# A change to a kernel

A Trainium2 kernel in Tile. Each change is traced through the code before it is run; then its result is given, and at the end why.

## The inputs

The reference program's inputs, by name, type and shape:

~~~text
x: float32 [8, 256, 1024]
itok_B_0_23: int32 [8]
itok_B_2_6: int32 [8]
itok_B_4_50: int32 [8]
itok_B_3_7: int32 [8]
L0_cond_W: float32 [1024, 1024]
L0_cond_b: float32 [1024]
L0_cond_lora_As: float32 [32, 1024, 16]
L0_cond_lora_Bs: float32 [32, 16, 1024]
L1_cond_W_gate: float32 [2752, 1024]
L1_cond_W_up: float32 [2752, 1024]
L1_cond_W_down: float32 [1024, 2752]
L1_cond_A_gate: float32 [1, 16, 16, 1024]
L1_cond_B_gate: float32 [1, 16, 2752, 16]
L1_cond_A_up: float32 [1, 16, 16, 1024]
L1_cond_B_up: float32 [1, 16, 2752, 16]
L1_cond_A_down: float32 [1, 16, 16, 2752]
L1_cond_B_down: float32 [1, 16, 1024, 16]
L2_cond_A: float32 [64, 1024, 16]
L2_cond_B: float32 [64, 16, 1024]
L3_cond_A: float32 [8, 1024, 16]
L3_cond_B: float32 [8, 16, 1024]
~~~

## The kernel

This version passes the check below. Parts that the changes do not touch are left out, as marked.

~~~python
from collections import defaultdict, deque
from contextlib import ExitStack
import concourse.bass as bass
import concourse.tile as tile
from concourse import mybir
from concourse._compat import with_exitstack
F32 = mybir.dt.float32
I32 = mybir.dt.int32
AF = mybir.ActivationFunctionType
ALU = mybir.AluOpType
P = 128
D = 1024
NC = D // P
HC = NC // 2
NB = 8
S = 256
R = 16
SLOTS1 = 16
SLOTS2 = 64
TB = 1024
BB = TB // S
NBLK = NB * S // TB
NN = TB // 512
F = 2752
FC = 21
FR = F - FC * P
GROUPS = ((0, 4), (4, 8), (8, 12), (12, 16), (16, 20), (20, 21))
REST = len(GROUPS) - 1
KQ = 4
PLACE = {1: 0, 2: 1, 5: 2, 6: 3, 7: 4, 3: 5, 4: 6}
SLOT = {1: 0, 3: 1, 2: 2, 5: 3, 6: 4, 7: 5, 4: 6}
ORDER = (1, 2, 3, 5, 6, 7, 4)
HPLACE = {1: 0, 2: 1, 3: 2, 5: 3, 6: 4, 7: 5, 4: 6}
WPLACE = {5: 0, 6: 1, 7: 2, 3: 3}
SHARE = {1: 1.1, 2: 0.8, 3: 1.1, 5: 0.7, 6: 0.3, 7: 0.3, 4: 0.8}
SHARE_REST = {1: 0.5, 2: 0.3, 3: 0.5, 5: 0.3, 6: 0.2, 7: 0.2, 4: 0.3}
BIG = 2048
NBIG = 22
@with_exitstack
def kernel_body(
    ctx: ExitStack,
    tc: tile.TileContext,
    xT: bass.AP,
    tok0: bass.AP,
    tok1: bass.AP,
    tok2: bass.AP,
    tok3: bass.AP,
    w0: bass.AP,
    b0: bass.AP,
    a0: bass.AP,
    bb0: bass.AP,
    wgu: list,
    wrem: bass.AP,
    wd2: bass.AP,
    wd: list,
    wrest: bass.AP,
    ag: bass.AP,
    au: bass.AP,
    ad: list,
    bgu: list,
    bd: bass.AP,
    a23: bass.AP,
    a2s: bass.AP,
    bb2: bass.AP,
    bb3: bass.AP,
    outT: bass.AP,
):
    nc = tc.nc
    const = ctx.enter_context(tc.tile_pool(name="const", bufs=1))
    upool = ctx.enter_context(tc.tile_pool(name="u", bufs=NBIG))
    apool = ctx.enter_context(tc.tile_pool(name="a", bufs=5))
    adpool = ctx.enter_context(tc.tile_pool(name="ad", bufs=2))
    bpool = ctx.enter_context(tc.tile_pool(name="b", bufs=1))
    bgpool = ctx.enter_context(tc.tile_pool(name="bg", bufs=2))
    tpool = ctx.enter_context(tc.tile_pool(name="t", bufs=2))
    dram = ctx.enter_context(tc.tile_pool(name="dram", bufs=1, space=bass.MemoryType.DRAM))
    ps_a = ctx.enter_context(tc.tile_pool(name="ps_a", bufs=2, space=bass.MemoryType.PSUM))
    ps_b = ctx.enter_context(tc.tile_pool(name="ps_b", bufs=1, space=bass.MemoryType.PSUM))
    ps_c = ctx.enter_context(tc.tile_pool(name="ps_c", bufs=1, space=bass.MemoryType.PSUM))
    ps_l = ctx.enter_context(tc.tile_pool(name="ps_l", bufs=4, space=bass.MemoryType.PSUM))
    def big(name):
        return upool.tile([P, BIG], F32, tag="u", name=name)
    def bank(pool, name):
        return pool.tile([P, 512], F32, tag=pool.name, name=name)
    ids = const.tile([P, 4, NB], I32, tag="ids", name="ids")
    for j, tok in enumerate((tok0, tok1, tok2, tok3)):
        nc.scalar.dma_start(out=ids[:, j, :], in_=tok[None, :].to_broadcast([P, NB]))
    part = const.tile([P, 1], I32, tag="part", name="part")
    nc.gpsimd.iota(part, pattern=[[0, 1]], base=0, channel_multiplier=1)
    part_f = const.tile([P, 1], F32, tag="part_f", name="part_f")
    nc.vector.tensor_copy(part_f, part)
    rank = const.tile([P, 1], I32, tag="rank", name="rank")
    nc.vector.tensor_single_scalar(rank, part, R - 1, op=ALU.bitwise_and)
    rank_f = const.tile([P, 1], F32, tag="rank_f", name="rank_f")
    nc.vector.tensor_copy(rank_f, rank)
    odd = const.tile([P, 1], I32, tag="odd", name="odd")
    nc.vector.tensor_single_scalar(odd, part, R, op=ALU.bitwise_and)
    odd_f = const.tile([P, 1], F32, tag="odd_f", name="odd_f")
    nc.vector.tensor_copy(odd_f, odd)
    nc.vector.tensor_scalar_mul(odd_f, odd_f, 1.0 / R)
    even_f = const.tile([P, 1], F32, tag="even_f", name="even_f")
    nc.vector.tensor_scalar(even_f, odd_f, -1.0, 1.0, op0=ALU.mult, op1=ALU.add)
    mask = const.tile([P, 512], F32, tag="mask", name="mask")
    nc.vector.memset(mask, 1.0)
    nc.vector.tensor_scalar_mul(mask[:, :S], mask[:, :S], even_f)
    nc.vector.tensor_scalar_mul(mask[:, S:], mask[:, S:], odd_f)
    off_a = const.tile([P, 4, NB], I32, tag="off_a", name="off_a")
    nc.vector.tensor_scalar(off_a, ids, float(P), part_f, op0=ALU.mult, op1=ALU.add)
    pairs = ids.rearrange("p l (k q) -> p l k q", q=2)
    sel = const.tile([P, 4, NBLK * NN], I32, tag="sel", name="sel")
    nc.vector.tensor_sub(sel, pairs[:, :, :, 1], pairs[:, :, :, 0])
    nc.vector.scalar_tensor_tensor(
        sel, sel, odd_f, pairs[:, :, :, 0], op0=ALU.mult, op1=ALU.add
    )
    off_b = const.tile([P, 4, NBLK], I32, tag="off_b", name="off_b")
    sel_v = sel.rearrange("p l (k n) -> p l k n", n=NN)
    for r in range(4):
        rows = slice(32 * r, 32 * r + 32)
        nc.vector.tensor_copy(off_b[rows], sel_v[rows, :, :, r // 2])
    nc.vector.tensor_scalar(off_b, off_b, float(R), rank_f, op0=ALU.mult, op1=ALU.add)
    off_d = const.tile([P, NBLK], I32, tag="off_d", name="off_d")
    for r in range(4):
        rows = slice(32 * r, 32 * r + 32)
        nc.vector.tensor_copy(off_d[rows], sel_v[rows, 1, :, r % 2])
    nc.vector.tensor_scalar(off_d, off_d, float(R), rank_f, op0=ALU.mult, op1=ALU.add)
    off_23 = const.tile([P, NBLK], I32, tag="off_23", name="off_23")
    for r in range(4):
        rows = slice(32 * r, 32 * r + 32)
        nc.vector.tensor_copy(off_23[rows], sel_v[rows, 2 + r % 2, :, r // 2])
    nc.vector.tensor_scalar(off_23, off_23, float(R), rank_f, op0=ALU.mult, op1=ALU.add)
    for r in (1, 3):
        rows = slice(32 * r, 32 * r + 32)
        nc.vector.tensor_single_scalar(off_23[rows], off_23[rows], float(SLOTS2 * R), op=ALU.add)
    bias = const.tile([P, NC], F32, tag="bias", name="bias")
    nc.scalar.dma_start(out=bias, in_=b0)
    quad_f = const.tile([P, 1], F32, tag="quad_f", name="quad_f")
    for r in range(4):
        nc.vector.memset(quad_f[32 * r : 32 * r + 32], float(r))
    row_f = const.tile([P, 1], F32, tag="row_f", name="row_f")
    nc.vector.scalar_tensor_tensor(
        row_f, rank_f, 4.0, quad_f, op0=ALU.mult, op1=ALU.add
    )
    off_gx = const.tile([P, NBLK, 2, NN], I32, tag="off_gx", name="off_gx")
    for g in range(2):
# ... lines 145 to 149 left out
    )
    def gather(t, table, off):
        nc.gpsimd.indirect_dma_start(
            out=t,
            out_offset=None,
            in_=table,
            in_offset=bass.IndirectOffsetOnAxis(ap=off, axis=0),
        )
    def gather_a(table, layer, blk, name, pool=apool, tag="a", width=NC * R):
        t = pool.tile([P, BB * width], F32, tag=tag, name=name)
        t = t[:, : BB * table.shape[1]].rearrange("p (b w) -> p b w", b=BB)
        for q in range(BB):
            b = blk * BB + q
            gather(t[:, q, :], table, off_a[:, layer, b : b + 1])
        return t
    def gather_b(table, off, name):
        t = bpool.tile([P, D], F32, tag="b", name=name)
        gather(t, table, off)
        return t
    def rank_out(ps, scale, name):
        t = tpool.tile([P, 512], F32, tag="t", name=name)
        nc.vector.scalar_tensor_tensor(t, ps, scale, mask, op0=ALU.mult, op1=ALU.mult)
        return t
    def shrink_into(ps, r, a, chunks, c, n, src, start, stop):
        v = a.rearrange("p b (r c) -> p (b r) c", c=chunks)[:, 2 * n * R : 2 * (n + 1) * R, c]
        nc.tensor.matmul(
            ps[32 * r : 32 * r + 32, :], v, src, start=start, stop=stop, skip_group_check=True
        )
    def shrink(a, src, scale, name):
        ps = bank(ps_l, name)
        for c in range(HC):
            for r in range(4):
                k = (r % 2) * HC + c
                shrink_into(ps, r, a, NC, k, r // 2, src[k][r // 2], c == 0, c == HC - 1)
        return rank_out(ps, scale, f"{name}_s")
    def expand(ps, b, i, t, lo, hi, start=False):
        nc.tensor.matmul(
            ps,
            b[lo:hi, i * P : (i + 1) * P],
            t[lo:hi, :],
            start=start,
            stop=True,
            skip_group_check=True,
        )
    def copy(dst, src, scale=1.0):
        nc.scalar.activation(dst, src, AF.Identity, scale=scale)
    units = []
    pending = []
    beside = deque()
    class Unit:
        def __init__(self, name, emit, share):
            self.name, self.emit, self.share = name, emit, share
            self.ahead = []
            units.append(self)
        def before(self, k, slot, f):
            self.ahead.append((k, slot, f))
        def at(self, slot, f):
            self.ahead.append((0, slot, f))
    ready = set()
    def queue(key, *items):
        beside.extend(items)
        beside.append((0, lambda: ready.add(key)))
    def need(key):
        while key not in ready:
            beside.popleft()[1]()
    def in_turn(*sums):
        items = []
        for i, (start, first, second) in enumerate(sums):
            if i == 0:
                items.append((0, start))
            items.append((1.4, first))
            if i + 1 < len(sums):
                items.append((0, sums[i + 1][0]))
            items.append((1.4, second))
        return items
# ... lines 225 to 227 left out
        def start():
            held.append(like(bank(ps_l, f"{name}_1")))
            copy(held[0], b12)
        def first():
            (p1,) = held
            sub(t3, b22, p1)
            sub(p1, p1, b11)
        def second():
            (p1,) = held
            p2 = like(bank(ps_l, f"{name}_2"))
            sub(p2, b22, p1)
            copy(t1, p1)
            copy(t2, p2)
            sub(t4, b21, p2)
        return start, first, second
    def flush():
        while pending:
            pending.pop(0)()
    def weight_sums(engine, a11, a12, a21, a22, s):
        w = a11.shape[-1]
        s2, s3, s4 = (s[:, j * w : (j + 1) * w] for j in range(3))
        engine.tensor_sub(s3, a11, a21)
        engine.tensor_add(a21, a21, a22)
        engine.tensor_sub(s2, a21, a11)
        engine.tensor_sub(s4, a12, s2)
        return {1: a11, 2: a12, 3: s4, 4: a22, 5: a21, 6: s2, 7: s3}
    def product(ps, w, moving, j, start=False):
        for k, (v, m) in enumerate(zip(w, moving)):
            nc.tensor.matmul(
                ps,
                v[j],
                m[j],
                start=start and k == 0,
                stop=k == len(moving) - 1,
                skip_group_check=True,
            )
    class Quads:
        deep = 2
        columns = (1, 0)
# ... lines 267 to 284 left out
        ENDS = {2: (0, 0, "E"), 6: (0, 1, "Z"), 7: (1, 1, "Y"), 4: (1, 0, "X")}
        KEY = {1: "B11", 2: "B21", 3: "B22", 5: "B12", 6: "B11", 7: "T3", 4: "B21"}
        def load(self, key):
            t = big(f"w_{self.name}_{key}")[:, : self.nq * 1024]
            self.raw[key] = t
            self.load_raw(key, t)
        def load_tok(self, s):
            i = ORDER[s]
            self.tok[i] = []
            for kk in range(2):
                need((self.blk, PLACE[i], kk))
                t = big(f"tk_{self.name}_{s}_{kk}")[:, : 7 * S]
                nc.sync.dma_start(out=t, in_=toks[self.blk][PLACE[i], kk])
                self.tok[i].append(t)
        def weights(self, i):
            return self.raw[self.KEY[i]].rearrange("p (q s m) -> p q s m", q=self.nq, s=4)
        def outer(self, out, a, b, op):
            if out not in self.raw:
                self.raw[out] = big(f"w_{self.name}_{out}")[:, : self.nq * 1024]
            f = nc.gpsimd.tensor_sub if op == "sub" else nc.gpsimd.tensor_add
            for q in range(self.nq):
                c = slice(q * 1024, (q + 1) * 1024)
                f(self.raw[out][:, c], self.raw[a][:, c], self.raw[b][:, c])
        def inner_sums(self, s):
            i = ORDER[s]
            w = self.weights(i)
            t = big(f"sw_{self.name}_{s}")[:, : self.nq * 1024]
            t = t.rearrange("p (s q m) -> p s q m", s=4, q=self.nq)
            m11, m12, m21, m22 = (w[:, :, j, :] for j in range(4))
            s1, s2, s3, s4 = (t[:, j] for j in range(4))
            nc.gpsimd.tensor_add(s1, m21, m22)
            nc.gpsimd.tensor_sub(s2, s1, m11)
            nc.gpsimd.tensor_sub(s3, m11, m21)
            nc.gpsimd.tensor_sub(s4, m12, s2)
            self.sums[i] = {1: m11, 2: m12, 3: s4, 4: m22, 5: s1, 6: s2, 7: s3}
        def result(self, key):
            t = big(f"c_{self.name}_{key}")[:, : self.nq * 1024]
            self.c[key] = t.rearrange("p (q i j t) -> p q i j t", q=self.nq, i=2, j=2)
        def operands(self, i):
            w, tok = self.sums.pop(i), self.tok.pop(i)
            return (
                lambda j, q, kk: w[j][:, q, kk * P : (kk + 1) * P],
                lambda j, kk: tok[kk][:, SLOT[j] * S : (SLOT[j] + 1) * S],
            )
        def step(self, s, at):
# ... lines 330 to 332 left out
            def half(pool, name):
                t = pool.tile([P, 512], F32, tag=pool.name, name=f"{name}_{n}")
                return t[:, : nq * S].rearrange("p (q t) -> p q t", q=nq)
            def block(ps, j, start=False):
                for q in range(nq):
                    for kk in range(self.deep):
                        nc.tensor.matmul(
                            ps[:, q, :],
                            w(j, q, kk),
                            tok(j, kk),
                            start=start and q == 0 and kk == 0,
                            stop=kk == self.deep - 1,
                            skip_group_check=True,
                        )
# ... lines 347 to 359 left out
            def view(c, r, k):
                return c[:, :, r, self.columns[k], :]
            def first(r, k, ps):
                if old is None:
                    copy(view(out, r, k), ps)
                else:
                    nc.vector.tensor_add(view(out, r, k), view(old, r, k), ps)
            def more(r, k, ps):
                nc.vector.tensor_add(view(out, r, k), view(out, r, k), ps)
                whole(r, k)
            also = {5: ("Z", "Y"), 6: ("Z", "X"), 7: ("Y", "X")}.get(i)
            def whole(r, k):
                if also:
                    a, b = (view(self.c[x], r, k) for x in also)
                    nc.vector.tensor_add(a, a, b)
# ... lines 375 to 398 left out
            def last():
                block(pa, 4)
                first(1, 0, pa)
                whole(1, 0)
                if i in self.ENDS:
                    n, table, key = self.ENDS[i]
                    self.done(n, table, self.c.pop(key))
            pending.append(last)
    class Down(Quads):
        deep = KQ
        columns = (0, 1)
        LIE = {1: (0, 0), 5: (0, 1), 6: (1, 0), 3: (1, 1), 2: (2, 0), 7: (2, 1)}
        def __init__(self, blk, name, done):
            self.blk, self.name, self.nq, self.done = blk, name, 2, done
            self.c, self.w, self.h, self.both = {}, {}, {}, {}
            self.units = []
            for s in range(len(ORDER)):
                u = Unit(f"{name}_{s}", lambda at, s=s: self.step(s, at), 0.7)
                u.before(2, 5, lambda s=s: self.load_first(s))
                u.before(1, 0, lambda s=s: self.load_second(s))
                u.before(1, 1, lambda s=s: self.sum_weights(s))
                u.before(1, 2, lambda s=s: self.sum_tokens(s))
                u.at(0, lambda s=s: need((self.name, s)))
                self.units.append(u)
        def source(self, i, k):
            c = slice(k * 1024, (k + 1) * 1024)
            if i in WPLACE:
                return wsum[WPLACE[i], :, c]
            return wd2[{1: 0, 2: 1, 4: 3}[i], :, c]
        def tiles(self, kind, s, count):
            return [
                big(f"{kind}{j}_{self.name}_{s}").rearrange("p (a c) -> p a c", a=2)
                for j in range(count)
            ]
        def load_first(self, s):
            i = ORDER[s]
            w, h = self.tiles("dw", s, 2), self.tiles("dh", s, 2)
            self.w[s], self.h[s] = w, h
            tok = hk[self.blk][HPLACE[i]]
            nc.sync.dma_start(out=w[0][:, 0], in_=self.source(i, 0))
            nc.sync.dma_start(out=w[0][:, 1], in_=self.source(i, 2))
            nc.sync.dma_start(out=h[0], in_=tok[:, 0:2])
            nc.sync.dma_start(out=h[1][:, 1], in_=tok[:, 3])
        def load_second(self, s):
            i = ORDER[s]
            self.w[s] += self.tiles("dx", s, 1)
            self.h[s] += self.tiles("dk", s, 1)
            both = self.both[s] = self.tiles("db", s, 1)[0]
            nc.sync.dma_start(out=both[:, 1], in_=self.source(i, 3))
            nc.sync.dma_start(out=self.w[s][2][:, 0], in_=self.source(i, 1))
            nc.sync.dma_start(out=self.h[s][2][:, 0], in_=hk[self.blk][HPLACE[i]][:, 2])
        def sum_weights(self, s):
            w = self.w[s]
            a11, a21, a12, a22 = w[0][:, 0], w[0][:, 1], w[2][:, 0], self.both[s][:, 1]
            s2, s4, s3 = w[1][:, 0], w[1][:, 1], w[2][:, 1]
            nc.gpsimd.tensor_sub(s3, a11, a21)
            nc.gpsimd.tensor_add(a21, a21, a22)
            nc.gpsimd.tensor_sub(s2, a21, a11)
            nc.gpsimd.tensor_sub(s4, a12, s2)
# ... lines 458 to 473 left out
            def place(tiles, j, a):
                if j == 4:
                    return both[:, a]
                t, b = self.LIE[j]
                return tiles[t][:, b]
            def weights(j, q, kk):
                return place(w, j, 1).rearrange("p (k q m) -> p k q m", k=KQ, q=2)[:, kk, q]
            def tokens(j, kk):
                return place(h, j, 0).rearrange("p (k t) -> p k t", k=KQ)[:, kk]
            return weights, tokens
    toks = [
        dram.tile([7, 2, P, 7 * S], F32, tag=f"toks{b}", name=f"toks{b}") for b in range(NBLK)
# ... lines 486 to 488 left out
        def add(cost, f):
            items.append((cost, f))
        def outer():
            for n in ("sa", "sb"):
                t[n] = big(f"{n}_{blk}_{kk}").rearrange("p (i c t) -> p i c t", i=2, c=2)
# ... lines 494 to 496 left out
            def start():
                for x in (a, b):
                    held.append(bank(ps_l, f"pq_{blk}_{kk}_{c}_{len(held)}"))
                    copy(held[-1], x[0])
            def first():
                p1, p2 = held
                nc.vector.tensor_sub(t["sb"][:, 0, c], p1, b[0])
                nc.vector.tensor_add(p2, p2, b[1])
            def second():
                p1, p2 = held
                copy(t["sa"][:, 0, c], p2)
                nc.vector.tensor_sub(p1, p2, a[0])
                copy(t["sa"][:, 1, c], p1)
                nc.vector.tensor_sub(t["sb"][:, 1, c], a[1], p1)
# ... lines 511 to 532 left out
            def store():
                nc.sync.dma_start(
                    out=toks[blk][place : place + count, kk, :, 3 * S :].rearrange("i p t -> p i t"),
                    in_=t[n, "t"].rearrange("p i s t -> p i (s t)"),
                )
                ready.update((blk, k, kk) for k in range(place, place + count))
# ... lines 539 to 552 left out
    x1d = [
        dram.tile([NN, 2, P, BIG], F32, tag=f"x1d{b}", name=f"x1d{b}") for b in range(NBLK)
    ]
    hd = [dram.tile([NN, P, BIG], F32, tag=f"hd{b}", name=f"hd{b}") for b in range(NBLK)]
    hk = [
        dram.tile([7, P, 4, KQ * S], F32, tag=f"hk{b}", name=f"hk{b}") for b in range(NBLK)
    ]
    wsum = dram.tile([4, P, 2 * BIG], F32, tag="wsum", name="wsum")
    def sum_down(c):
        t = big(f"wo_{c}").rearrange("p (j c) -> p j c", j=4)
        cols = slice(c * 512, (c + 1) * 512)
        nc.gpsimd.dma_start(out=t, in_=wd2[:, :, cols].rearrange("j p c -> p j c"))
        a11, a12, a21, a22 = (t[:, j] for j in range(4))
        nc.gpsimd.tensor_add(a22, a21, a22)
        nc.gpsimd.tensor_sub(a21, a11, a21)
        nc.gpsimd.tensor_sub(a11, a22, a11)
        nc.gpsimd.tensor_sub(a12, a12, a11)
        for j, x in enumerate((a22, a11, a21, a12)):
            nc.gpsimd.dma_start(out=wsum[j, :, cols], in_=x)
    sts = [{} for _ in range(NBLK)]
    arrival = [c + h for c in range(HC) for h in (0, HC)]
    def layer0(blk):
        st = sts[blk]
        def load_x():
            st["x"] = xs = [[None] * NN for _ in range(NC)]
            t = {}
            for n in range(NN):
                for h in range(2):
                    t[n, h] = big(f"x_{blk}_{n}_{h}").rearrange("p (c t) -> p c t", c=HC)
                for i, k in enumerate(arrival):
                    xs[k][n] = t[n, k // HC][:, k % HC, :]
                    at = blk * TB + n * 512
                    (nc.sync, nc.scalar)[i % 2 if blk == 0 else 0].dma_start(
                        out=xs[k][n], in_=xT[k * P : (k + 1) * P, at : at + 512]
                    )
            st["a0"] = gather_a(a0, 0, blk, f"a0_{blk}")
            st["b0"] = gather_b(bb0, off_b[:, 0, blk : blk + 1], f"b0_{blk}")
        def sum_x(c):
            xs = st["x"]
            t = big(f"xt_{blk}_{c}").rearrange("p (j t) -> p j t", j=4)
            b = xs[c] + xs[c + HC]
            t1, t2, t3, t4 = (t[:, j] for j in range(4))
            nc.vector.tensor_sub(t3, b[3], b[1])
            nc.vector.tensor_sub(t1, b[1], b[0])
            nc.vector.tensor_add(t2, t3, b[0])
            nc.vector.tensor_sub(t4, b[2], t2)
            st.setdefault("xm", {})[c] = {
                1: b[0], 2: b[2], 3: b[3], 4: t[:, 3], 5: t[:, 0], 6: t[:, 1], 7: t[:, 2]
            }
        def x1(k, n):
            key = "x1", n, k % 2
            if key not in st:
                st[key] = big(f"x1_{blk}_{n}_{k % 2}").rearrange(
                    "p (i c t) -> p i c t", i=2, c=2
                )
            return st[key][:, k // HC, (k // 2) % 2, :]
        def load_w(o):
            t = big(f"w0_{blk}_{o}").rearrange("p (j k) -> p j k", j=2)
            for j in range(2):
                nc.sync.dma_start(out=t[:, j], in_=w0[o + j * HC].rearrange("p c m -> p (c m)"))
            st["w", o] = t
        def sum_w(o):
            t = st["w", o]
            a = [t[:, j, h * 512 : (h + 1) * 512] for j in (0, 1) for h in (0, 1)]
            w = weight_sums(nc.vector, *a, big(f"sw0_{blk}_{o}"))
            st["ws", o] = [
                {j: x[:, c * P : (c + 1) * P] for j, x in w.items()} for c in range(HC)
            ]
        def first_shrink():
            st["t0"] = shrink(st["a0"], st["x"], 2.0, f"t0_{blk}")
        def with_bias(k, n, ps):
            nc.vector.scalar_tensor_tensor(
                x1(k, n), ps, bias[:, k : k + 1], st["x"][k][n], op0=ALU.add, op1=ALU.add
            )
        def more(k, n, ps):
            nc.vector.tensor_add(x1(k, n), x1(k, n), ps)
        def finished(kk):
            for n in range(NN):
                nc.sync.dma_start(
                    out=x1d[blk][n, kk], in_=st["x1", n, kk].rearrange("p i c t -> p (i c t)")
                )
            if blk == 0:
                beside.extend(prepare_tokens(blk, kk, [st["x1", n, kk] for n in range(NN)]))
        def plain(o, at):
            p, x = o + HC, st["x"]
            pss = {}
            at(0)
            for n in range(NN):
                for j in (o, p):
                    pss[j, n] = bank((ps_a, ps_l)[n], f"pp_{blk}_{j}_{n}")
                for i, c in enumerate(arrival):
                    for j in (o, p):
                        nc.tensor.matmul(
                            pss[j, n],
                            st["w", o][:, j // HC, c * P : (c + 1) * P],
                            x[c][n],
                            start=i == 0,
                            stop=i == NC - 1,
                        )
            first_shrink()
            for j in (o, p):
                for n in range(NN):
                    expand(pss[j, n], st["b0"], j, st["t0"], 64 * n, 64 * n + 64)
            for j in (o, p):
                for n in range(NN):
                    with_bias(j, n, pss[j, n])
            at(1)
            at(2)
            at(3)
            at(4)
        def job(o, at):
            p = o + HC
            w, moving = st["ws", o], [st["xm"][c] for c in range(HC)]
            n = f"0_{blk}_{o}"
            at(0)
            flush()
            pa, pc = bank(ps_a, f"pa_{n}"), bank(ps_c, f"pc_{n}")
            product(pa, w, moving, 1, True)
            with_bias(o, 0, pa)
            at(1)
            product(pc, w, moving, 5, True)
            with_bias(p, 1, pc)
            at(2)
# ... lines 676 to 682 left out
            at(5)
            pb = bank(ps_b, f"pb_{n}")
            product(pb, w, moving, 2, True)
            at(6)
            product(pa, w, moving, 4)
            pl = bank(ps_l, f"pl_{n}")
            b, t = st["b0"], st["t0"]
            expand(pb, b, o, t, 0, 64)
            expand(pc, b, o, t, 64, 128)
            expand(pa, b, p, t, 0, 64)
            expand(pl, b, p, t, 64, 128, start=True)
            more(o, 0, pb)
            more(o, 1, pc)
            with_bias(p, 0, pa)
            more(p, 1, pl)
            at(7)
        for i, o in enumerate((0, 2, 1, 3)):
            if blk == 0 and i == 0:
                u = Unit("0_plain", lambda at, o=o: plain(o, at), 0)
                u.before(1, 0, lambda o=o: load_w(o))
                u.before(1, 0, load_x)
                for c in range(HC):
                    u.before(1, 0, lambda c=c: sum_x(c))
            else:
                u = Unit(f"0_{blk}_{o}", lambda at, o=o: job(o, at), 1.3)
                u.before(1, 0, lambda o=o: load_w(o))
                u.before(1, 3, lambda o=o: sum_w(o))
                if i == 0:
                    u.before(1, 0, load_x)
                    for c in range(HC):
                        u.before(1, 4 + c // 2, lambda c=c: sum_x(c))
                    u.at(4, first_shrink)
            if i % 2:
                u.at(8, lambda kk=o % 2: finished(kk))
            if blk == 1 and i > 1:
                for c in ((0,), (1, 2))[i - 2]:
                    u.at((6, 0)[i - 2], lambda c=c: sum_down(c))
    def gate_up(blk):
        st = sts[blk]
        st["td"] = [
            const.tile([P, 512], F32, tag=f"td{n}", name=f"td_{blk}_{n}") for n in range(NN)
        ]
        def tables(g):
            b = bgpool.tile([P, 2, NN, P], F32, tag="bg", name=f"bgu_{blk}_{g}")
            for table in range(2):
                for n in range(NN):
                    gather(b[:, table, n], bgu[g], off_gx[:, blk, table, n : n + 1])
            st["bgu", g] = b
            chunks = ad[g].shape[1] // R
            st["ad", g] = (
                gather_a(ad[g], 1, blk, f"ad_{blk}_{g}", pool=adpool, tag="ad", width=4 * R),
                chunks,
            )
        def shrink_hidden(g, n, h):
            a, chunks = st["ad", g]
            ps = bank(ps_l, f"pd_{blk}_{g}_{n}")
            for r in range(len(h)):
                shrink_into(ps, r, a, chunks, r, n, h[r], True, True)
            rows, td = slice(0, 32 * len(h)), st["td"][n]
            if g == REST:
                nc.vector.memset(td, 0.0)
            nc.vector.tensor_add(td[rows], td[rows], ps[rows])
        def expand_gu(table, n, g, r, ps, cols=slice(0, P), outs=slice(0, P)):
            rows = slice(32 * r, 32 * r + 32)
            nc.tensor.matmul(
                ps[outs],
                st["bgu", g][rows, table, n, cols],
                st["t"][rows, table, n, :],
                start=True,
                stop=True,
                skip_group_check=True,
            )
        def job(g):
            held = {}
            def raw(key, t):
                nc.sync.dma_start(out=t, in_=wgu[g][int(key[1]) - 1, int(key[2]) - 1])
# ... lines 759 to 761 left out
                def lora():
                    for r in range(4):
                        lo[r] = bank(ps_l, f"pl_{blk}_{g}_{n}_{table}_{r}")
                        expand_gu(table, n, g, r, lo[r])
# ... lines 766 to 768 left out
                def each(f, *get):
                    for r in range(4):
                        beside.append((0.69, lambda r=r: f(*(x(r) for x in get))))
                def at(t):
                    return lambda r: t[:, r]
                def bank_of(r):
                    return lo[r]
# ... lines 776 to 789 left out
                    def send(place, t, kh):
                        nc.sync.dma_start(
                            out=hk[blk][place, :, :, g * S : (g + 1) * S],
                            in_=t[:, 2 * kh : 2 * kh + 2].rearrange("p r (j t) -> p (r j) t", j=2),
                        )
                    def store():
                        if g == KQ:
                            nc.sync.dma_start(
                                out=hd[blk][n], in_=u.rearrange("p r t -> p (r t)")
                            )
                            return
                        held["h", n] = u
                        for kh in (0, 1) if n == 0 else (1,):
                            send(n + kh, u, kh)
# ... lines 804 to 819 left out
                    def send_sums():
                        send(HPLACE[7], u, 0)
                        send(HPLACE[5], u, 1)
                        send(HPLACE[6], held["h", 0], 0)
                        send(HPLACE[4], held["h", 0], 1)
# ... lines 825 to 833 left out
            def raw(key, t):
                kh, table = int(key[1]) - 1, int(key[2]) - 1
                if table == 0:
                    nc.sync.dma_start(out=t, in_=wrem[kh, 0])
                    return
                nc.sync.dma_start(out=t[:, :512], in_=wrem[kh, 1, :, :512])
                w = t[:, 512:].rearrange("p (c m) -> p c m", m=P)
                for j in range(2):
                    a = st["agu"][j].rearrange("p b (r c) -> p c (b r)", c=NC)
                    nc.scalar.copy(
                        w[:, :, j * BB * R : (j + 1) * BB * R], a[:, kh * HC : (kh + 1) * HC, :]
                    )
# ... lines 846 to 856 left out
                def spread(j):
                    src = slice(64 * j + 32 * n, 64 * j + 32 * n + 32)
                    ps = bank(ps_l, f"pt_{blk}_{n}_{j}")
                    for r in range(4):
                        copy(ps[32 * r : 32 * r + 32], u[src, 1, :], 0.5)
                    nc.vector.tensor_mul(t[:, j, n, :], ps, mask)
                for j in range(2):
                    beside.append((0.69, lambda j=j: spread(j)))
                def lora():
                    for j in range(3):
                        lo.append(bank(ps_l, f"plr_{blk}_{n}_{j}"))
                    expand_gu(0, n, REST, 0, lo[0])
                    expand_gu(1, n, REST, 0, lo[1])
                    for j in range(2):
                        half = slice(FR * j, FR * j + FR)
                        expand_gu(j, n, REST, 1, lo[2], slice(0, FR), half)
                def gates():
                    nc.scalar.activation(lo[0], g[:, 0], AF.Sigmoid)
                    nc.scalar.activation(lo[2][:FR], g[:FR, 1], AF.Sigmoid)
                    copy(u[:FR, 1], g[FR:, 1])
                left = slice(0, FR)
                def hidden():
                    nc.vector.memset(hr[FR:, 1, n], 0.0)
                    shrink_hidden(REST, n, [hr[:, 0, n], hr[:, 1, n]])
                def multiply(to, x, y):
                    beside.append((0.69, lambda: nc.vector.tensor_mul(to(), x(), y())))
# ... lines 883 to 893 left out
            def shrink_tables():
                st["agu"] = [
                    gather_a(t, 1, blk, f"agu_{blk}_{j}") for j, t in enumerate((ag, au))
                ]
# ... lines 898 to 902 left out
    def down_projection(blk):
        st = sts[blk]
        st["x2"] = [[None] * NN for _ in range(NC)]
        x2 = st["x2"]
# ... lines 907 to 918 left out
            def add(k):
                nc.vector.tensor_add(c[:, k], c[:, k], x1[:, k % 2, k // 2])
            queue(("x2", blk, mh, n), *((0.69, lambda k=k: add(k)) for k in range(HC)))
        two = Down(blk, f"d_{blk}", done)
        def load_h():
            st["h"] = []
            for n in range(NN):
                t = big(f"h_{blk}_{n}")
                nc.sync.dma_start(out=t, in_=hd[blk][n])
                st["h"].append(t.rearrange("p (r t) -> p r t", r=4))
# ... lines 929 to 946 left out
        def rank_rows():
            for n in range(NN):
                rows = slice(64 + 32 * n, 96 + 32 * n)
                t = big(f"rr_{blk}_{n}").rearrange("p (r t) -> p r t", r=4)[rows]
                for r in range(4):
                    copy(t[:, r], st["td"][n][32 * r : 32 * r + 32], 0.5)
                nc.vector.tensor_add(t[:, 0:2], t[:, 0:2], t[:, 2:4])
                nc.vector.tensor_add(t[:, 0], t[:, 0], t[:, 1])
                nc.vector.tensor_mul(st["hr"][rows, 1, n], t[:, 0], mask[rows])
        def load_w(o, g):
            if g == REST and o % 2:
                t = st["w", o - 1, g][:, 1024:]
            else:
                t = big(f"wd_{blk}_{g}_{o}")
            k = 1 if g == REST else 2
            nc.sync.dma_start(
                out=t[:, : (2 if g == REST else 4) * k * P],
                in_=wd[g - KQ][o].rearrange("p c m -> p (c m)"),
            )
            if g == REST and o == 0:
                wr = st["wr"] = big(f"wr_{blk}")[:, :D]
                gather(wr, bd, off_d[:, blk : blk + 1])
                nc.sync.dma_start(out=wr[:FR], in_=wrest)
            st["w", o, g] = t
        def sum_w(o, g):
            t, p = st["w", o, g], o + HC
            k = 1 if g == REST else 2
            if g == REST:
                wr = st["wr"]
                a = t[:, :P], wr[:, o * P : (o + 1) * P], t[:, P : 2 * P], wr[:, p * P : (p + 1) * P]
            else:
                a = [t[:, j * 2 * P : (j + 1) * 2 * P] for j in range(4)]
            w = weight_sums(nc.gpsimd, *a, t[:, 4 * k * P :])
            st.setdefault(("wt", o), []).extend(
                {j: x[:, c * P : (c + 1) * P] for j, x in w.items()} for c in range(k)
            )
        def job(o, at):
# ... lines 984 to 986 left out
            def more(k, j, ps):
                nc.vector.tensor_add(x2[k][j], x2[k][j], ps)
            at(0)
            pa, pc = bank(ps_a, f"pa_{n}"), bank(ps_c, f"pc_{n}")
            product(pa, w, moving, 1, True)
            more(o, 0, pa)
            at(1)
            product(pc, w, moving, 5, True)
            more(p, 1, pc)
            at(2)
# ... lines 997 to 1003 left out
            at(5)
            pb = bank(ps_b, f"pb_{n}")
            product(pb, w, moving, 2, True)
            more(o, 0, pb)
            at(6)
# ... lines 1009 to 1011 left out
            def last():
                product(pa, w, moving, 4)
                more(p, 0, pa)
            pending.append(last)
        def tables23():
            st["a23"] = gather_b(a23, off_23[:, blk : blk + 1], f"a23_{blk}")
            st["b2"] = gather_a(bb2, 2, blk, f"bb2_{blk}")
            st["b3"] = gather_a(bb3, 3, blk, f"bb3_{blk}")
            a_s = gather_a(a2s, 2, blk, f"a2s_{blk}")
            v, w = (x.rearrange("p b (r c) -> p (b r) c", c=NC) for x in (a_s, st["b3"]))
            ps = bank(ps_l, f"pba_{blk}")
            for c in range(NC):
                for n in range(NN):
                    both = slice(2 * n * R, 2 * (n + 1) * R)
                    nc.tensor.matmul(
                        ps[64 * n : 64 * n + 32, : 2 * R],
                        v[:, both, c],
                        w[:, both, c],
                        start=c == 0,
                        stop=c == NC - 1,
                    )
            ba = st["ba"] = const.tile([P, P], F32, tag="ba", name=f"ba_{blk}")
            nc.gpsimd.memset(ba, 0.0)
            for n in range(NN):
                rows, at = slice(64 * n, 64 * n + 32), 64 * n + 32
                nc.vector.tensor_scalar_mul(ba[rows, at : at + R], ps[rows, :R], even_f[rows])
                nc.vector.tensor_scalar_mul(
                    ba[rows, at + R : at + 2 * R], ps[rows, R : 2 * R], odd_f[rows]
                )
        def shrink23(chunks):
            for mh in range(2):
                for n in range(NN):
                    need(("x2", blk, mh, n))
            if chunks[0] == 0:
                st["p23"] = bank(ps_l, f"p23_{blk}")
            for c in chunks:
                for r in range(4):
                    shrink_into(
                        st["p23"],
                        r,
                        (st["b2"], st["b3"])[r % 2],
                        NC,
                        c,
                        r // 2,
                        st["x2"][c][r // 2],
                        c == 0,
                        c == NC - 1,
                    )
        def last_layers():
            flush()
            x2 = st["x2"]
            shrink23([HC - 1, NC - 1])
            ps = st["p23"]
            t = rank_out(ps, 1.0, f"t2_{blk}")
            nc.tensor.matmul(ps, st["ba"], t, start=False, stop=True, skip_group_check=True)
            t = rank_out(ps, 1.0, f"t23_{blk}")
            for o in range(NC):
                pss = [bank((ps_l, ps_a)[o % 2], f"p23_{blk}_{o}_{n}") for n in range(NN)]
                for n in range(NN):
                    expand(pss[n], st["a23"], o, t, 64 * n, 64 * n + 64, start=True)
                for n in range(NN):
                    nc.vector.tensor_add(x2[o][n], x2[o][n], pss[n])
                    at = blk * TB + n * 512
                    def store(o=o, n=n, at=at):
                        nc.scalar.dma_start(
                            out=outT[o * P : (o + 1) * P, at : at + 512], in_=x2[o][n]
                        )
                    if blk + 1 < NBLK:
                        beside.append((0.2, store))
                    else:
                        store()
        def next_tokens(kk):
            h = []
            for n in range(NN):
                t = big(f"xn_{blk}_{n}_{kk}")
                nc.sync.dma_start(out=t, in_=x1d[blk + 1][n, kk])
                h.append(t.rearrange("p (i c t) -> p i c t", i=2, c=2))
            beside.extend(prepare_tokens(blk + 1, kk, h))
        if blk + 1 < NBLK:
            for kk in range(2):
                two.units[1 + 2 * kk].at(0, lambda kk=kk: next_tokens(kk))
        for o in range(HC):
            u = Unit(f"2_{blk}_{o}", lambda at, o=o: job(o, at), 1.2)
            for g in (KQ, REST):
                u.before(2, 0, lambda o=o, g=g: load_w(o, g))
                u.before(1, 3, lambda o=o, g=g: sum_w(o, g))
            if o == 0:
                u.before(3, 4, rank_rows)
                u.before(2, 0, load_h)
                u.before(1, 4, sum_h)
                u.at(0, lambda: need(("hm", blk)))
                u.before(2, 5, tables23)
            else:
                u.at(5, lambda o=o: shrink23([o - 1, o - 1 + HC]))
        units[-1].at(9, last_layers)
    for blk in range(NBLK):
        layer0(blk)
    for blk in range(NBLK):
        gate_up(blk)
        down_projection(blk)
    hooks = defaultdict(list)
    for i, u in enumerate(units):
        for k, slot, f in u.ahead:
            hooks[(i - k, slot) if i >= k else (-1, 0)].append(f)
    for f in hooks[-1, 0]:
        f()
    for i, u in enumerate(units):
        def at(slot):
            for f in hooks.pop((i, slot), ()):
                f()
            spent = 0
            while beside and spent < u.share:
                cost, f = beside.popleft()
                f()
                spent += cost
        u.emit(at)
        for slot in sorted(s for j, s in list(hooks) if j == i):
            for f in hooks.pop((i, slot), ()):
                f()
    flush()
def _weight(np, w_t):
    k, m = w_t.shape
    return np.ascontiguousarray(w_t.reshape(k // P, P, m // P, P).transpose(2, 1, 0, 3))
def _shrink(np, a):
    s, k, r = a.shape
    return np.ascontiguousarray(
        a.reshape(s, k // P, P, r).transpose(0, 2, 3, 1).reshape(s * P, k // P * r)
    )
def _groups():
    out = [(f0 * P, f1 * P) for f0, f1 in GROUPS]
    out[-1] = (out[-1][0], F)
    return out
def kernel(**inputs):
# ... lines 1145 to 1147 left out
    given = {k: np.asarray(v) for k, v in inputs.items()}
    def expands(a):
        return np.ascontiguousarray(a.reshape(-1, a.shape[-1]))
    g = given
# ... lines 1152 to 1155 left out
    def expand_gu(f0, f1):
        t = np.stack([x[:, :, f0:f1] for x in (bg, bu)])
        t = np.pad(t, ((0, 0), (0, 0), (0, 0), (0, 4 * P - (f1 - f0))))
        return np.ascontiguousarray(t.reshape(-1, P))
    def quads(tables, q):
        w = np.stack(tables).reshape(2, 2, 2, 2, P, q, 2, P)
        w = w.transpose(1, 0, 4, 5, 6, 2, 3, 7)
        return np.ascontiguousarray(w.reshape(2, 2, P, -1))
    def shrink_down(lo, hi):
        a = a_down[:, lo:hi]
        return _shrink(np, np.pad(a, ((0, 0), (0, -(hi - lo) % P), (0, 0))))
    def pairs(f0, f1):
        w = _weight(np, down[f0 * P : f1 * P])
        w = np.stack([w[:HC], w[HC:]], 1)
        w = w.transpose(0, 2, 1, 3, 4)
        return np.ascontiguousarray(w.reshape(HC, P, -1, P))
    whole = FC * P
    last = slice(whole - P, whole)
    down2 = down[: KQ * 4 * P].reshape(KQ, 2, 2, P, 2, 2, 2, P)
    down2 = down2.transpose(4, 1, 3, 6, 2, 0, 5, 7)
    g_rest = np.concatenate([gate[:, last], gate[:, whole:], up[:, whole:]], 1)
    u_rest = np.concatenate([up[:, last], np.zeros((D, P), up.dtype)], 1)
    arrays = {
        "xT": np.ascontiguousarray(g["x"].reshape(NB * S, D).T),
        "tok0": g["itok_B_0_23"],
        "tok1": g["itok_B_2_6"],
        "tok2": g["itok_B_4_50"],
        "tok3": g["itok_B_3_7"],
        "w0": _weight(np, g["L0_cond_W"].T),
        "b0": np.ascontiguousarray(g["L0_cond_b"].reshape(NC, P).T),
        "a0": _shrink(np, g["L0_cond_lora_As"]),
        "bb0": expands(g["L0_cond_lora_Bs"]),
        "wgu": [
            quads([gate[:, f0 * P : f1 * P], up[:, f0 * P : f1 * P]], 2) for f0, f1 in GROUPS[:-1]
# ... lines 1190 to 1194 left out
        "ag": _shrink(np, g["L1_cond_A_gate"][0].transpose(0, 2, 1)),
        "au": _shrink(np, g["L1_cond_A_up"][0].transpose(0, 2, 1)),
        "ad": [shrink_down(lo, hi) for lo, hi in _groups()],
        "bgu": [expand_gu(lo, hi) for lo, hi in _groups()],
        "bd": expands(g["L1_cond_B_down"][0].transpose(0, 2, 1)),
        "a23": np.concatenate([expands(g[f"L{i}_cond_A"].transpose(0, 2, 1)) for i in (2, 3)]),
        "a2s": _shrink(np, g["L2_cond_A"]),
        "bb2": _shrink(np, g["L2_cond_B"].transpose(0, 2, 1)),
        "bb3": _shrink(np, g["L3_cond_B"].transpose(0, 2, 1)),
    }
    nc = bacc.Bacc("TRN2", target_bir_lowering=False, num_devices=1)
    sent, args = {}, {}
    def declare(name, a):
        sent[name] = np.ascontiguousarray(a)
        return nc.dram_tensor(
            name, a.shape, mybir.dt.from_np(a.dtype), kind="ExternalInput"
        ).ap()
    for name, a in arrays.items():
        if isinstance(a, list):
            args[name] = [declare(f"in_{name}_{i}_dram", part) for i, part in enumerate(a)]
        else:
            args[name] = declare(f"in_{name}_dram", a)
    args["outT"] = nc.dram_tensor("out_0_dram", (D, NB * S), F32, kind="ExternalOutput").ap()
# ... lines 1218 to 1220 left out
    got = r.results[0]["out_0_dram"]
    return np.ascontiguousarray(got.T).reshape(NB, S, D)
~~~

## The check

Each version is built for the chip and then run in the instruction-level simulator with its race detector on. The run must end, and the outputs must be finite and agree with the reference within bounds. A version can fail by a data race, a semaphore race, a deadlock, NaN or inf, wrong values, a read of memory that it has not written, or a refusal by the build. The simulator fills memory that was never written with NaN and refuses most reads of bytes that still belong to an earlier tile. Tile gives a tile its slot at its first write; tiles of one tag take their slots in the order in which the code first writes them, while other ready work may be reordered; a deadlock over slots is found when the kernel is built. The race detector takes semaphore waits and drains, with what follows from them, as order. Queue order serves between TensorE's matmuls and transposes, except in the row-tile case below; on another engine it does not order a compute instruction's write after an earlier compute instruction's read, whatever the distance. It also counts as data races, when nothing orders them, two engines on one PSUM bank and 32-partition quadrant, reads included; two matmuls from different row tiles of one tiling mode into one bank and quadrant; and two Pool instructions in which different Q7 cores both read or both write the same 16 partitions, the cores being counted from each operand's start partition. A wait on an engine's compute instruction covers its earlier compute instructions. Most reads of SBUF or PSUM bytes last written under another tensor's name are refused, padding included.

## Change 1, to the kernel above

~~~diff
--- before.py
+++ after.py
@@ -34,6 +34,8 @@
 WPLACE = {5: 0, 6: 1, 7: 2, 3: 3}
 SHARE = {1: 1.1, 2: 0.8, 3: 1.1, 5: 0.7, 6: 0.3, 7: 0.3, 4: 0.8}
 SHARE_REST = {1: 0.5, 2: 0.3, 3: 0.5, 5: 0.3, 6: 0.2, 7: 0.2, 4: 0.3}
+TAIL = (0, 2, 4, 6)
+WARM = 3
 BIG = 2048
 NBIG = 22
 @with_exitstack
@@ -63,6 +65,7 @@
     a2s: bass.AP,
     bb2: bass.AP,
     bb3: bass.AP,
+    b23: bass.AP,
     outT: bass.AP,
 ):
     nc = tc.nc
@@ -82,9 +85,12 @@
         return upool.tile([P, BIG], F32, tag="u", name=name)
     def bank(pool, name):
         return pool.tile([P, 512], F32, tag=pool.name, name=name)
+    zero = big("zero")[:, :512]
+    nc.vector.memset(zero, 0.0)
+    ps_zero = bank(ps_b, "ps_zero")
     ids = const.tile([P, 4, NB], I32, tag="ids", name="ids")
     for j, tok in enumerate((tok0, tok1, tok2, tok3)):
-        nc.scalar.dma_start(out=ids[:, j, :], in_=tok[None, :].to_broadcast([P, NB]))
+        nc.gpsimd.dma_start(out=ids[:, j, :], in_=tok[None, :].to_broadcast([P, NB]))
     part = const.tile([P, 1], I32, tag="part", name="part")
     nc.gpsimd.iota(part, pattern=[[0, 1]], base=0, channel_multiplier=1)
     part_f = const.tile([P, 1], F32, tag="part_f", name="part_f")
@@ -132,7 +138,7 @@
         rows = slice(32 * r, 32 * r + 32)
         nc.vector.tensor_single_scalar(off_23[rows], off_23[rows], float(SLOTS2 * R), op=ALU.add)
     bias = const.tile([P, NC], F32, tag="bias", name="bias")
-    nc.scalar.dma_start(out=bias, in_=b0)
+    nc.gpsimd.dma_start(out=bias, in_=b0)
     quad_f = const.tile([P, 1], F32, tag="quad_f", name="quad_f")
     for r in range(4):
         nc.vector.memset(quad_f[32 * r : 32 * r + 32], float(r))
@@ -582,9 +588,10 @@
                 for i, k in enumerate(arrival):
                     xs[k][n] = t[n, k // HC][:, k % HC, :]
                     at = blk * TB + n * 512
-                    (nc.sync, nc.scalar)[i % 2 if blk == 0 else 0].dma_start(
-                        out=xs[k][n], in_=xT[k * P : (k + 1) * P, at : at + 512]
-                    )
+                    q = (nc.sync, nc.scalar)[i % 2 if blk == 0 else 0]
+                    if blk == 0 and n == 0 and i < 4:
+                        load_piece(q, k)
+                    q.dma_start(out=xs[k][n], in_=xT[k * P : (k + 1) * P, at : at + 512])
             st["a0"] = gather_a(a0, 0, blk, f"a0_{blk}")
             st["b0"] = gather_b(bb0, off_b[:, 0, blk : blk + 1], f"b0_{blk}")
         def sum_x(c):
@@ -606,6 +613,16 @@
                     "p (i c t) -> p i c t", i=2, c=2
                 )
             return st[key][:, k // HC, (k // 2) % 2, :]
+        def load_piece(q, k):
+            if ("w", 0) not in st:
+                st["w", 0] = big(f"w0_{blk}_0").rearrange("p (j k) -> p j k", j=2)
+            c = slice(k, k + 1 if k % HC == 0 else k + HC - 1)
+            q.dma_start(
+                out=st["w", 0][:, :, c.start * P : c.stop * P].rearrange(
+                    "p j (c m) -> p j c m", m=P
+                ),
+                in_=w0[0 : HC + 1 : HC, :, c, :].rearrange("j p c m -> p j c m"),
+            )
         def load_w(o):
             t = big(f"w0_{blk}_{o}").rearrange("p (j k) -> p j k", j=2)
             for j in range(2):
@@ -637,6 +654,8 @@
             p, x = o + HC, st["x"]
             pss = {}
             at(0)
+            for _ in range(WARM):
+                nc.tensor.matmul(ps_zero, zero[:, :P], zero, start=True, stop=True)
             for n in range(NN):
                 for j in (o, p):
                     pss[j, n] = bank((ps_a, ps_l)[n], f"pp_{blk}_{j}_{n}")
@@ -699,7 +718,6 @@
         for i, o in enumerate((0, 2, 1, 3)):
             if blk == 0 and i == 0:
                 u = Unit("0_plain", lambda at, o=o: plain(o, at), 0)
-                u.before(1, 0, lambda o=o: load_w(o))
                 u.before(1, 0, load_x)
                 for c in range(HC):
                     u.before(1, 0, lambda c=c: sum_x(c))
@@ -1018,6 +1036,8 @@
             st["b2"] = gather_a(bb2, 2, blk, f"bb2_{blk}")
             st["b3"] = gather_a(bb3, 3, blk, f"bb3_{blk}")
             a_s = gather_a(a2s, 2, blk, f"a2s_{blk}")
+            rows_b = big(f"b23_{blk}")[:, :D]
+            gather(rows_b, b23, off_23[:, blk : blk + 1])
             v, w = (x.rearrange("p b (r c) -> p (b r) c", c=NC) for x in (a_s, st["b3"]))
             ps = bank(ps_l, f"pba_{blk}")
             for c in range(NC):
@@ -1030,18 +1050,36 @@
                         start=c == 0,
                         stop=c == NC - 1,
                     )
-            ba = st["ba"] = const.tile([P, P], F32, tag="ba", name=f"ba_{blk}")
-            nc.gpsimd.memset(ba, 0.0)
+            ba = const.tile([P, 2 * R], F32, tag="ba", name=f"ba_{blk}")
             for n in range(NN):
-                rows, at = slice(64 * n, 64 * n + 32), 64 * n + 32
-                nc.vector.tensor_scalar_mul(ba[rows, at : at + R], ps[rows, :R], even_f[rows])
-                nc.vector.tensor_scalar_mul(
-                    ba[rows, at + R : at + 2 * R], ps[rows, R : 2 * R], odd_f[rows]
-                )
+                rows = slice(64 * n, 64 * n + 32)
+                nc.vector.tensor_scalar_mul(ba[rows, :R], ps[rows, :R], even_f[rows])
+                nc.vector.tensor_scalar_mul(ba[rows, R:], ps[rows, R : 2 * R], odd_f[rows])
+            st["b3_rows"] = rows_b, ba
+        def table3():
+            rows_b, ba = st.pop("b3_rows")
+            pss = [bank(ps_l, f"pbb_{blk}_{n}") for n in range(NN)]
+            for c in range(NC):
+                for n in range(NN):
+                    rows = slice(64 * n, 64 * n + 32)
+                    nc.tensor.matmul(
+                        pss[n][:, c * 2 * R : (c + 1) * 2 * R],
+                        rows_b[rows, c * P : (c + 1) * P],
+                        ba[rows],
+                        start=True,
+                        stop=True,
+                        skip_group_check=True,
+                    )
+            for n in range(NN):
+                v = st["b3"].rearrange("p b (r c) -> p (b r) c", c=NC)
+                v = v[:, 2 * n * R : 2 * (n + 1) * R]
+                new = pss[n][:, : NC * 2 * R].rearrange("p (c r) -> p r c", c=NC)
+                nc.vector.tensor_add(v, v, new)
         def shrink23(chunks):
             for mh in range(2):
                 for n in range(NN):
                     need(("x2", blk, mh, n))
+            need(("b3", blk))
             if chunks[0] == 0:
                 st["p23"] = bank(ps_l, f"p23_{blk}")
             for c in chunks:
@@ -1062,15 +1100,19 @@
             x2 = st["x2"]
             shrink23([HC - 1, NC - 1])
             ps = st["p23"]
-            t = rank_out(ps, 1.0, f"t2_{blk}")
-            nc.tensor.matmul(ps, st["ba"], t, start=False, stop=True, skip_group_check=True)
             t = rank_out(ps, 1.0, f"t23_{blk}")
+            if blk + 1 == NBLK:
+                spare = big("spare").rearrange("p (j t) -> p j t", j=4)
             for o in range(NC):
                 pss = [bank((ps_l, ps_a)[o % 2], f"p23_{blk}_{o}_{n}") for n in range(NN)]
                 for n in range(NN):
                     expand(pss[n], st["a23"], o, t, 64 * n, 64 * n + 64, start=True)
                 for n in range(NN):
-                    nc.vector.tensor_add(x2[o][n], x2[o][n], pss[n])
+                    if blk + 1 == NBLK and o in TAIL and n == 1:
+                        copy(spare[:, TAIL.index(o)], pss[n])
+                        nc.gpsimd.tensor_add(x2[o][n], x2[o][n], spare[:, TAIL.index(o)])
+                    else:
+                        nc.vector.tensor_add(x2[o][n], x2[o][n], pss[n])
                     at = blk * TB + n * 512
                     def store(o=o, n=n, at=at):
                         nc.scalar.dma_start(
@@ -1101,6 +1143,7 @@
                 u.before(1, 4, sum_h)
                 u.at(0, lambda: need(("hm", blk)))
                 u.before(2, 5, tables23)
+                u.before(1, 5, lambda: queue(("b3", blk), (0.9, table3)))
             else:
                 u.at(5, lambda o=o: shrink23([o - 1, o - 1 + HC]))
         units[-1].at(9, last_layers)
@@ -1201,6 +1244,7 @@
         "a2s": _shrink(np, g["L2_cond_A"]),
         "bb2": _shrink(np, g["L2_cond_B"].transpose(0, 2, 1)),
         "bb3": _shrink(np, g["L3_cond_B"].transpose(0, 2, 1)),
+        "b23": np.concatenate([expands(g[f"L{i}_cond_B"]) for i in (2, 3)]),
     }
     nc = bacc.Bacc("TRN2", target_bir_lowering=False, num_devices=1)
     sent, args = {}, {}
~~~

### Trace

1. Hunks in order.
- Constants `TAIL = (0, 2, 4, 6)`, `WARM = 3`; new argument `b23`.
- `zero`: a tag `u` tile, 512 columns memset; `ps_zero` from `ps_b` (bufs=1).
- The `ids` and `bias` DMAs move to gpsimd.
- `load_x` calls `load_piece(q, k)` for blk 0, n 0, i<4; it fills `st["w", 0]` in four DMAs; `load_w(0)` of `0_plain` goes.
- `plain`: three matmuls into `ps_zero`.
- `tables23`: `rows_b` (tag `u`) gathered from `b23` by `off_23`; `ba` shrinks to [128, 32], its memset goes.
- `table3`: two `ps_l` banks, 16 matmuls, two adds into `st["b3"]`; queued under key `("b3", blk)`, needed in `shrink23`.
- `last_layers`: one `rank_out` and the `ba` matmul go; `spare` (tag `u`), ScalarE copy and gpsimd add for o in `TAIL`, n=1, last block.
- Host: `b23` concatenates the layer 2 and 3 B tables.

2. Warm-up. Are the operands written and the bank free? `memset(zero, 0.0)` covers the 512 columns read by `zero[:, :P]` and `zero`. K=128, M=128, N=512 fp32 is one bank. The three matmuls are TensorE writes from one tile, for which queue order serves. `ps_zero` is first written in `plain`, which uses only `ps_a` and `ps_l`; the next `ps_b` tile, `pb` in `job`, comes later and waits for those matmuls only. Nothing reads `ps_zero`; its release depends on all accessors, here the writers.

3. `ids` and `bias` on gpsimd. Same dtypes, and a source may repeat. Their readers are VectorE instructions that get semaphores from Tile; the gathers queued behind need offsets such as `off_a` and `off_b`, which need `ids`, issued earlier on that queue. No cycle forms.

4. `load_piece`. Is all of `st["w", 0]` written? `arrival` = 0, 4, 1, 5, 2, 6, 3, 7. k=0: `slice(0,1)`; k=4: `slice(4,5)`; k=1: `slice(1,4)`; k=5: `slice(5,8)`. Chunks 0..7 once each, columns 0..1023 of both j. `w0[0:5:4]` picks o=0 and 4, as `load_w` did with `o + j * HC`. `plain` reads `[:, j // HC, c*P:(c+1)*P]` with j 0 and 4: same layout. `load_x` runs from `hooks[-1, 0]`, after `load_piece` is defined.

5. Slots of tag `u` at the start: `zero`, w, 4 x tiles, 4 `xt` tiles are 10 of 22, plus the prefetch for the next unit; `zero` is freed after the warm-up. In the down projection `rows_b` adds one tile from two units before `2_blk_0` until `table3` runs, at the latest at slot 5 of `2_blk_1`. The live count there cannot be formed, since `Down.step`, `done`, `sum_h` and `prepare_tokens` are partly left out. If the peak was 22, this tile could give a slot deadlock at build; open.

6. `b23` layout. Each `L*_cond_B` has shape (slot, R, D): `bb2` is `_shrink` of its transpose, (slot, D, R). `expands` gives rows slot·16+rank of width 1024, layer 3 after `SLOTS2 * R` = 1024 rows, like `a23`. `off_23` quadrant r selects layer `2 + r % 2`, pair `r // 2`. So partitions 0..31 and 64..95 of `rows_b` hold B2 rows for n=0 and n=1; all 128 partitions are written.

7. Arithmetic. `ps[(b,i),(b',j)] = Σ_d A2_b[d,i]·B3_b'[j,d]`. `ba[rows, :R]` times `even_f` keeps partitions 0..15 for b'=0, `ba[rows, R:]` times `odd_f` keeps 16..31 for b'=1: block diagonal. The old code added `Σ_i ba[i,j]·t2[i]` to the layer 3 quadrant, with `t2[i] = Σ_d B2[i,d]·x[d]`. The new matmul gives `out[m,(b,j)] = Σ_i B2_b[i, c·128+m]·ba[(b,i),(b,j)]`, which added to `B3[j, c·128+m]` yields the same sum. Both scales are 1.0. Index check: `v` is `p (b r) c`, rows 32n..32n+32; `new` is `p r c` over columns c·32+r; both [128, 32, 8], and `_shrink` puts d = c·128+p. They agree.

8. Unwritten `ba`? Only `ba[rows]`, partitions 0..31 and 64..95, all 32 columns, is read, and the two multiplies write exactly these. The removed gpsimd memset ordered nothing else. The `ba` slot (bufs=1) for blk 1 is freed by `table3` of blk 0.

9. `table3` in PSUM. n=0 is row tile 0 into `pss[0]`, n=1 is row tile 64 into `pss[1]`; do two row tiles meet in a bank? Two live tiles have separate banks, so not here. c=0 writes columns 0..31, c=3 96..127, c=7 224..255, all 128 partitions; `new` reads `: 256`. Each `start=True` clears the bank's bits; the Trainium skill, PSUM — Partial Sum Buffer, states that this clears bits and leaves data, and nothing accumulates here. Both operands start at the same partition, 0 or 64, with K=32 and M=128, as `expand_gu` has. An earlier tenant of the slot is ordered by its release, which includes its non-TensorE readers.

10. The add into `st["b3"]`. One PSUM input, one SBUF input, fp32. It overwrites bytes that the `pba` matmuls read as `w`; it depends on `pss`, `ba`, `ps` and so on those matmuls. Does `shrink23` see the updated table? `need(("b3", blk))` pops until `table3` is traced and the key set. The `queue` hook fires one unit before `2_blk_0`, `tables23` two units before, the first `shrink23` in `2_blk_1`. `tables23` precedes `table3`, so `b3_rows` exists.

11. `ps_l` pressure (bufs=4). `table3` takes two banks. `p23` is taken only after `need`. `beside` is first-in first-out, and `table3` is one item appended behind whole sequences. It may run at an `at` inside a `Down` step or `job`; the printed parts hold `pa`, `pb`, `pc` there; any `ps_l` use lies in left-out lines. Its banks are released by its own two adds.

12. Tail. `spare` columns j=0..3 match `TAIL.index(o)` for o=0, 2, 4, 6, each written by `copy` before the gpsimd read. For even o the banks come from `ps_l`: ScalarE reads `pss[1]`, VectorE `pss[0]`, different tiles and banks. The gpsimd add has SBUF operands only, all from partition 0, so each Q7 core keeps its own 16 partitions. With `p23` released after the single `rank_out`, `ps_l` has room. Both `copy` and `store` sit on the scalar queue: store(0,1) waits for the gpsimd add, which waits for copy(0), traced earlier. Later copies are not needed by earlier stores, so no cycle. `tpool` loses one tile.

13. Weighing. No printed line gives a certain fault: coverage, layouts and the folded product close. The riskiest new access is the in-place add to `st["b3"]`, closed by `need(("b3", blk))` and the chain through `ba`; next the row-tile matmuls, closed by one `bank` per n. The possible fault is a slot deadlock on tag `u` from `rows_b`, which cannot be counted. A pass is forecast, with deadlock the likeliest alternative.

Verdict before the run: it passes the check (chance of passing: 77 in 100).

### Result

The version passed the check. It also gave the right result on a Trainium2 chip.

## Why change 1 passed

A near version failed with a data race:

~~~text
PsumBankConflict: PSUM bank conflict (core 0): PE WRITE(pbb_0_4805) and the earlier PE WRITE(pbb_0_4805) both use PSUM bank 5, partitions 0-31, and nothing orders them: the earlier instruction is PE instruction #1890 and engine PE is only synchronized with PE instructions through #1865. PSUM collision: two Tensor Engine matmuls from different row tiles (stationary operands at SBUF partitions 0 and 64, tiling mode 32x128) write the same PSUM bank quadrant (partitions 0-127 and 0-127) without ordering. The PE array runs different row tiles of one tiling mode concurrently; on trn2 this is NRT error 1004 (PSUM_COLLISION) at 4 or more fp32 columns per matmul and silently wrong sums at 1-2 columns [cut]
~~~

From that version to this one:

~~~diff
--- before.py
+++ after.py
@@ -1059,11 +1059,10 @@
         def table3():
             rows_b, ba = st.pop("b3_rows")
-            ps = bank(ps_l, f"pbb_{blk}")
-            v = ps.rearrange("p (n r c) -> p n r c", n=NN, c=NC)
+            pss = [bank(ps_l, f"pbb_{blk}_{n}") for n in range(NN)]
             for c in range(NC):
                 for n in range(NN):
                     rows = slice(64 * n, 64 * n + 32)
                     nc.tensor.matmul(
-                        v[:, n, :, c],
+                        pss[n][:, c * 2 * R : (c + 1) * 2 * R],
                         rows_b[rows, c * P : (c + 1) * P],
                         ba[rows],
@@ -1072,10 +1071,14 @@
                         skip_group_check=True,
                     )
-            b3 = st["b3"].rearrange("p b w -> p (b w)")
-            nc.vector.tensor_add(b3, b3, ps)
+            for n in range(NN):
+                v = st["b3"].rearrange("p b (r c) -> p (b r) c", c=NC)
+                v = v[:, 2 * n * R : 2 * (n + 1) * R]
+                new = pss[n][:, : NC * 2 * R].rearrange("p (c r) -> p r c", c=NC)
+                nc.vector.tensor_add(v, v, new)
         def shrink23(chunks):
             for mh in range(2):
                 for n in range(NN):
                     need(("x2", blk, mh, n))
+            need(("b3", blk))
             if chunks[0] == 0:
                 st["p23"] = bank(ps_l, f"p23_{blk}")
@@ -1141,5 +1144,5 @@
                 u.at(0, lambda: need(("hm", blk)))
                 u.before(2, 5, tables23)
-                u.before(1, 5, table3)
+                u.before(1, 5, lambda: queue(("b3", blk), (0.9, table3)))
             else:
                 u.at(5, lambda o=o: shrink23([o - 1, o - 1 + HC]))
~~~

The weakest place was `table3`. Its matmuls alternate n=0 and n=1, with stationary operand `rows_b[rows, ...]` and `rows = slice(64 * n, 64 * n + 32)`. These are two row tiles, K=32 at partitions 0 and 64, each writing all 128 PSUM partitions.

The deciding rule is that matmuls from different row tiles of one tiling mode must not write one bank and quadrant unordered; queue order does not cover them. The message states it, and the Trainium skill, PSUM — Partial Sum Buffer, agrees: error 1004 from 4 fp32 columns per matmul. These write 32.

The near version took one `ps = bank(ps_l, f"pbb_{blk}")` and wrote `v[:, n, :, c]`, so n=0 used columns 0..255 and n=1 columns 256..511 of one bank. Disjoint columns do not help. The message matches: both writes are to `pbb_0_4805`, bank 5, stationary partitions 0 and 64, tiling mode 32x128. A chip run of the near version: not run.

The line that holds is `pss = [bank(ps_l, f"pbb_{blk}_{n}") for n in range(NN)]`. Each row tile has its own live tile and bank, and the 8 matmuls into a bank come from one row tile. The single add over `ps` becomes one add per n, where `new` reorders `(c r)` into the `r c` view of `st["b3"]`.

The trace in hindsight. Step 9 decided it: it asked whether two row tiles meet in a bank and closed with one `bank` per n. Step 13 ranked that access second, behind the add into `st["b3"]`; the near version failed on it.

The pass settles the open doubts: the tag `u` count of step 5 and the `ps_l` pressure of step 11 gave no slot deadlock at build. Both rested partly on left-out lines. Step 6 inferred the shape of the B tables from `_shrink`, and step 9's remark on an earlier tenant of the slot assumed how releases order; the run found neither wrong values nor a race there.

To carry over. When a change adds matmuls with K below 128 whose stationary operands start at different partitions, check that each row tile writes its own PSUM tile. Separate columns of one bank and quadrant do not keep them apart.
